# A change to a kernel

A Trainium2 kernel in raw Bass. Each change is traced through the code before it is run; then its result is given, and at the end why.

## The inputs

From the reference program:

~~~python
kernel_name = 'mk_flamingo_gated_d2_seqx_r8_421dc9'
~~~

The reference program's inputs, by name, type and shape:

~~~text
x: float32 [4, 256, 256]
ctx_1024: float32 [4, 256, 128]
mask_BxS2_bf1: bool [4, 256]
g_xattn: float32 [2]
g_ffn: float32 [2]
L0_xattn_in_proj_w: float32 [256, 128]
L0_xattn_conv_w: float32 [256, 1, 4]
L0_xattn_conv_b: float32 [256]
L0_xattn_x_proj_w: float32 [40, 256]
L0_xattn_dt_proj_w: float32 [256, 8]
L0_xattn_dt_proj_b: float32 [256]
L0_xattn_A_log: float32 [256, 16]
L0_xattn_D: float32 [256]
L0_ffn_gate_w: float32 [64, 256]
L0_ffn_wg: float32 [64, 256, 96]
L0_ffn_wu: float32 [64, 256, 96]
L0_ffn_wd: float32 [64, 96, 256]
L1_xattn_Wq: float32 [256, 2048]
L1_xattn_Wk: float32 [128, 1024]
L1_xattn_Wv: float32 [128, 1024]
L1_xattn_Wo: float32 [2048, 256]
L1_ffn_w1: float32 [1024, 256]
L1_ffn_b1: float32 [1024]
L1_ffn_ln_g: float32 [1024]
L1_ffn_ln_b: float32 [1024]
L1_ffn_w2: float32 [256, 1024]
L1_ffn_b2: float32 [256]
~~~

## The kernel

This version passes the check below. Parts that the changes do not touch are left out, as marked.

~~~python
from contextlib import ExitStack
import concourse.bass as bass
from concourse import mybir
ALU = mybir.AluOpType
ACT = mybir.ActivationFunctionType
AX = mybir.AxisListType
F32 = mybir.dt.float32
F32R = mybir.dt.float32r
BF16 = mybir.dt.bfloat16
I32 = mybir.dt.int32
U32 = mybir.dt.uint32
U8 = mybir.dt.uint8
P = 128
class Chain:
    def __init__(self, engine, sem):
        self.engine, self.sem, self.base, self.n = engine, sem, 0, 0
    def step(self, ins):
        self.n += 1
        ins.then_inc(self.sem, 1)
    def wait(self, back=0):
        self.engine.wait_ge(self.sem, self.base + self.n - back)
    def link(self, ins):
        self.step(ins)
        self.wait()
B, L, H, DM = 4, 256, 256, 128
NT = B * L // P
NS, NCONV, DTR = 16, 4, 8
DT = H // P
E, K, CAP, I = 64, 8, 64, 96
SLOTS = E * CAP
NH, NKV, DH = 16, 8, 128
FI = 1024
FT = FI // P
EPS = 1e-5
MAGIC = 12582912.0
GROUP = 4
RING = 4
NG = E // GROUP
NPAIR = E // 2
PAD = NCONV - 1
MASKED = -1e30
def build_program(nc, t, out):
    with ExitStack() as ctx:
        mamba_scope = ExitStack()
        def sb(name, shape, dt=F32, scope=ctx):
            return scope.enter_context(nc.sbuf_tensor(name, shape, dt))
        def sem(name):
            return ctx.enter_context(nc.semaphore(name))
        ps = ctx.enter_context(nc.psum_tensor("ps", [P, 8, 512], F32))
        xin = nc.dram_tensor("expert_in", (SLOTS, H), F32, kind="Internal").ap()
        eout = nc.dram_tensor("expert_out", (SLOTS + 1, H), F32, kind="Internal").ap()
        ident = sb("ident", [P, P])
        identb = sb("identb", [P, P], BF16)
        ones = sb("ones", [P, P])
        onesb = sb("onesb", [P, P], BF16)
        before = sb("before", [P, P], BF16)
        mhalf = sb("mhalf", [P, 8])
        x = sb("x", [P, NT, H])
        xn = sb("xn", [P, NT, H])
# ... lines 60 to 62 left out
        tg = sb("tg", [P, 4])
        stats = sb("stats", [P, NT, 6])
        mv = sb("mv", [P, NT, 2])
# ... lines 66 to 72 left out
        wgu = sb("wgu", [P, RING, 2, GROUP, 2 * I])
        wdn = sb("wdn", [P, RING, GROUP, H])
        gwT = sb("gwT", [P, 2, E])
        def msb(name, shape, dt=F32):
            return sb(name, shape, dt, mamba_scope)
# ... lines 78 to 129 left out
        w1T = sb("w1T", [P, 2, FI], BF16)
        w2T = sb("w2T", [P, FT, H], BF16)
        wmean = sb("wmean", [P, 2])
# ... lines 133 to 141 left out
        def psb(name, shape, dt=F32):
            return sb(name, shape, dt, prep_scope)
# ... lines 144 to 153 left out
        G = sb("G", [P, 2, K, H])
        xb = ebuf[:, 0:2 * H].rearrange("p (a h) -> p a h", a=2)
# ... lines 156 to 173 left out
        flat_a = wgu[:].rearrange("p a b c d -> p (a b c d)")
        flat_b = wdn[:].rearrange("p a b c -> p (a b c)")
        hbuf = flat_a[:, 0:2 * FI].rearrange("p (a n) -> p a n", a=2)
        sqbuf = flat_a[:, 2 * FI:3 * FI]
        lng, lnb, b1v = (flat_a[:, k * FI:(k + 1) * FI] for k in (3, 4, 5))
        b2v = flat_b[:, 0:H]
        xq = flat_b[:, H:2 * H].bitcast(BF16)[:, 0:H]
        xqT = flat_b[:, 2 * H:3 * H].bitcast(BF16)[:, 0:H]
        hq = flat_b[:, 3 * H:5 * H].bitcast(BF16)
        hqT = flat_b[:, 5 * H:7 * H].bitcast(BF16)
        yb = flat_b[:, 7 * H:9 * H].rearrange("p (a n) -> p a n", a=2)
        fs = sb("fs", [P, 16])
        d_ctx, d_win, d_small, d_x = sem("d_ctx"), sem("d_win"), sem("d_small"), sem("d_x")
        d_zero, d_attn, d_ffn = sem("d_zero"), sem("d_attn"), sem("d_ffn")
        d_w = [sem(f"d_w{k}") for k in range(RING)]
# ... lines 189 to 205 left out
        logits_ready, lsub_ready, pexp_ready = sem("logits_ready"), sem("lsub_ready"), sem("pexp_ready")
        chosen_ready, pos_ready, idx_ready = sem("chosen_ready"), sem("pos_ready"), sem("idx_ready")
        dve_steps, act_steps, pool_steps = sem("dve_steps"), sem("act_steps"), sem("pool_steps")
        d_out = [sem("d_out0"), sem("d_out1")]
        d_vec = sem("d_vec")
        d_xe = [sem(f"d_xe{k}") for k in range(4)]
        d_eo = [sem(f"d_eo{k}") for k in range(2)]
# ... lines 213 to 228 left out
        pT_in_psum, pT_hi, pT_ready = sem("pT_in_psum"), sem("pT_hi"), sem("pT_ready")
        av_done, o_hi, o_ready, o_added = sem("av_done"), sem("o_hi"), sem("o_ready"), sem("o_added")
        x3_ready = sem("x3_ready")
        f_ve, f_root, f_xn, f_sq = sem("f_ve"), sem("f_root"), sem("f_xn"), sem("f_sq")
        f_q, f_qT, f_qTr, f_h, f_hs, f_act = (sem("f_q"), sem("f_qT"), sem("f_qTr"), sem("f_h"), sem("f_hs"),
                                              sem("f_act"))
        f_hn, f_sq2, f_hq, f_hqT, f_hqTr, f_y, f_out = (sem("f_hn"), sem("f_sq2"), sem("f_hq"), sem("f_hqT"),
                                                        sem("f_hqTr"), sem("f_y"), sem("f_out"))
        mb_ready = sem("mb_ready")
        f_hs1, f_steps = sem("f_hs1"), sem("f_steps")
        comb_steps, ln_steps, inv_steps = sem("comb_steps"), sem("ln_steps"), sem("inv_steps")
        block = ctx.enter_context(nc.Block())
        def wait_count(engine, s, n):
            if not isinstance(n, int) or n > 0:
                engine.wait_ge(s, n)
        def bank(k):
            return ps[:, k, :]
        def cols(ap, a, b):
            return ap[:, a:b]
        @block.sync
        def _(sp_):
            dma = sp_.dma_start
            dma(ctx_tm[:], t["ctx_1024"].rearrange("b (c p) d -> p (b c) d", p=P)).then_inc(d_ctx, 16)
            with nc.allow_non_contiguous_dma(reason="a few hundred values"):
                dma(win[:], t["L0_xattn_in_proj_w"].rearrange("(t p) d -> p t d", p=P)).then_inc(d_win, 16)
                dma(convw[:], t["L0_xattn_conv_w"].rearrange("(t p) a k -> p t (a k)", p=P)).then_inc(d_win, 16)
                dma(xpw[:], t["L0_xattn_x_proj_w"]).then_inc(d_small, 16)
                dma(dtw[:], t["L0_xattn_dt_proj_w"].rearrange("(t p) r -> p t r", p=P)).then_inc(d_small, 16)
                dma(gw_nat[:], t["L0_ffn_gate_w"]).then_inc(d_small, 16)
                dma(convb[:], t["L0_xattn_conv_b"].rearrange("(t p) -> p t", p=P)).then_inc(d_small, 16)
                dma(dtb[:], t["L0_xattn_dt_proj_b"].rearrange("(t p) -> p t", p=P)).then_inc(d_small, 16)
                dma(dskip[:], t["L0_xattn_D"].rearrange("(t p) -> p t", p=P)).then_inc(d_small, 16)
                dma(alog[:], t["L0_xattn_A_log"].rearrange("(t p) n -> p t n", p=P)).then_inc(d_small, 16)
                dma(gates[:, 0:2], t["g_xattn"].partition_broadcast(P)).then_inc(d_small, 16)
                dma(gates[:, 2:4], t["g_ffn"].partition_broadcast(P)).then_inc(d_small, 16)
            dma(x[:], t["x"].rearrange("b (c p) h -> p (b c) h", p=P)).then_inc(d_x, 16)
            dma(mk8[:].rearrange("p b l -> p (b l)"),
                t["mask"].rearrange("b l -> (b l)").partition_broadcast(P)).then_inc(d_small, 16)
            sp_.wait_ge(zeros_ready, 1)
            for k in range(4):
                dma(xin[1024 * k:1024 * (k + 1)].rearrange("(p r) h -> p (r h)", p=P), zeros[:]).then_inc(d_zero, 16)
            dma(eout[SLOTS:SLOTS + 1], zeros[0:1, 0:H]).then_inc(d_zero, 16)
            def weights(group, slot, wait):
                if wait is not None:
                    sp_.wait_ge(down_done, wait)
                es = slice(group * GROUP, group * GROUP + GROUP) if isinstance(group, int) else \
                    bass.ds(group * GROUP, GROUP)
                for k, name in enumerate(("L0_ffn_wg", "L0_ffn_wu")):
                    dma(wgu[:, slot, k], t[name][es].rearrange("e (p j) i -> p e (j i)", j=2)).then_inc(d_w[slot], 16)
                dma(wdn[0:I, slot], t["L0_ffn_wd"][es].rearrange("e i h -> i e h")).then_inc(d_w[slot], 16)
            for g in range(RING):
                weights(g, g, None)
            sp_.wait_ge(idx_ready, 2)
            dma(wk, t["L1_xattn_Wk"]).then_inc(d_attn, 16)
            dma(wvv, t["L1_xattn_Wv"]).then_inc(d_attn, 16)
            dma(wq[:], t["L1_xattn_Wq"].rearrange("(j p) n -> p j n", p=P)).then_inc(d_attn, 16)
            dma(wo[:], t["L1_xattn_Wo"].rearrange("(h p) n -> p h n", p=P)).then_inc(d_attn, 16)
            dma(w1, t["L1_ffn_w1"].rearrange("(c p) h -> p c h", p=P)).then_inc(d_ffn, 16)
            sp_.wait_ge(kvT_in_psum, 4)
            dma(w2[:], t["L1_ffn_w2"].rearrange("(c p) n -> p c n", p=P)).then_inc(d_ffn, 16)
            sp_.wait_ge(d_scat[0], 16 * 32)
            sp_.wait_ge(d_scat[1], 16 * 32)
            sp_.wait_ge(wtern_ready, 1)
            def rows(p, j, wait):
                if wait is not None:
                    sp_.wait_ge(xeT_in_psum, wait)
                at = slice(P * p, P * p + P) if isinstance(p, int) else bass.ds(P * p, P)
                dma(xe[:, j % 4], xin[at]).then_inc(d_xe[j % 4], 16)
            for p in range(4):
                rows(p, p, None)
# ... lines 299 to 306 left out
            feed(NPAIR // 8 - 1, True)
            sp_.wait_ge(down_done, NPAIR)
            for dst, name in ((b1v, "L1_ffn_b1"), (lng, "L1_ffn_ln_g"), (lnb, "L1_ffn_ln_b"), (b2v, "L1_ffn_b2")):
                dma(dst, t[name].partition_broadcast(P)).then_inc(d_vec, 16)
            out_rows = out.rearrange("b (c p) h -> (b c) p h", p=P)
            def store(c, k):
                sp_.wait_ge(f_out, c + 1)
                dst = out_rows[c] if isinstance(c, int) else \
                    out_rows[bass.ds(c, 1)].rearrange("a p h -> (a p) h")
                dma(dst, yb[:, k, :]).then_inc(d_out[k], 16)
            with sp_.Fori(0, NT // 2) as r:
                for k in range(2):
                    store(2 * r + k, k)
            for k in range(2):
                sp_.wait_ge(d_out[k], 16 * (NT // 2))
                sp_.wait_ge(d_eo[k], 16 * (NPAIR // 2))
            sp_.wait_ge(d_zero, 80)
        @block.gpsimd
        def _(pool):
            chain = Chain(pool, pool_steps)
            nc.gpsimd.memset(ident[:], 0.0).then_inc(pool_steps, 1)
            nc.gpsimd.memset(ones[:], 1.0).then_inc(pool_steps, 1)
            nc.gpsimd.memset(onesb[:], 1.0).then_inc(pool_steps, 1)
            nc.gpsimd.memset(picks[:], 0.0).then_inc(pool_steps, 1)
            chain.n = 4
            chain.wait()
            chain.link(nc.gpsimd.affine_select(out=ident[:], in_=ident[:], compare_op=ALU.not_equal, fill=1.0, base=0,
                                               pattern=[[-1, P]], channel_multiplier=1))
            nc.gpsimd.tensor_copy(identb[:], ident[:]).then_inc(consts_ready, 1)
            nc.gpsimd.affine_select(out=before[:], in_=onesb[:], compare_op=ALU.is_gt, fill=0.0, base=0,
                                    pattern=[[1, P]], channel_multiplier=-1).then_inc(consts_ready, 1)
            nc.gpsimd.memset(mhalf[:], -0.5).then_inc(consts_ready, 1)
            for part in (0, 64, 96):
                chain.link(nc.gpsimd.affine_select(out=picks[:], in_=picks[:], compare_op=ALU.not_equal, fill=1.0,
                                                   base=-part, pattern=[[-1, 32]], channel_multiplier=1))
            nc.gpsimd.tensor_copy(sel[:], picks[:].unsqueeze(2).to_broadcast([P, 32, P])).then_inc(sel_ready, 1)
            nc.gpsimd.iota(iota_e[:], [[1, E]], base=0, channel_multiplier=0,
                           allow_small_or_imprecise_dtypes=True).then_inc(consts_ready, 1)
            nc.gpsimd.iota(iota_slot[:], [[CAP, E]], base=0, channel_multiplier=0,
                           allow_small_or_imprecise_dtypes=True).then_inc(consts_ready, 1)
            pool.wait_ge(consts_ready, 3)
            pool.wait_ge(ve_ready, 1)
            nc.gpsimd.tensor_tensor(rstd[:], ve[:], mhalf[:], ALU.pow).then_inc(rstd_ready, 1)
            pool.wait_ge(d_zero, 80)
            for hb in range(2):
                pool.wait_ge(ve_ready, 2 + hb)
                nc.gpsimd.tensor_tensor(rstd[:, 4 * hb:4 * hb + 4], ve[:, 4 * hb:4 * hb + 4], mhalf[:, 0:4],
                                        ALU.pow).then_inc(rstd_ready, 1)
                pool.wait_ge(idx_ready, hb + 1)
                pool.wait_ge(xn_ready, 4 * (hb + 1))
                for c in range(4 * hb, 4 * hb + 4):
                    for k in range(K):
                        nc.gpsimd.indirect_dma_start(
                            xin, bass.IndirectOffsetOnAxis(ap=idx_s[:, c * K + k:c * K + k + 1], axis=0),
                            xn[:, c, :], None, bounds_check=SLOTS - 1, oob_is_err=False).then_inc(d_scat[hb], 16)
            def put(p, j):
                pool.wait_ge(eo_ready, p + 1)
                at = slice(P * p, P * p + P) if isinstance(p, int) else bass.ds(P * p, P)
                pool.dma_start(eout[at], eo[:, j % 2]).then_inc(d_eo[j % 2], 16)
            with pool.Fori(0, NPAIR // 2) as r:
                for j in range(2):
                    put(2 * r + j, j)
            for k in range(2):
                pool.wait_ge(d_eo[k], 16 * (NPAIR // 2))
            pool.wait_ge(mn_ready, 2 * NKV)
            pool.wait_ge(wternT_ready, 4)
            def gather(b, cc, k):
                if cc == 0 and k == 0:
                    pool.wait_ge(idx_here, b + 1)
                    nc.gpsimd.tensor_tensor(spare_pool[:], mhalf[:, 0:2], mhalf[:, 0:2], ALU.mult)
                nc.gpsimd.indirect_dma_start(
# ... lines 378 to 380 left out
            def root3(b):
                pool.wait_ge(ve3_ready, b + 1)
                nc.gpsimd.tensor_tensor(rstd3[:], ve3[:], mhalf[:, 0:2], ALU.pow)\
                    .then_inc(rstd3_ready, 1)
            def normalise(b, h):
                i = NH * b + h
                pool.wait_ge(p_inv, i + 1)
                wait_count(pool, pT_in_psum, i - 1)
                nc.gpsimd.tensor_tensor(pn[:, h % 2], pr[:, h % 2],
                                        pinv[:, h % 2, :].unsqueeze(2).to_broadcast([P, 2, L]), ALU.mult)\
                    .then_inc(p_ready, 1)
            def attend(b, first, last):
                for h in range(NH):
                    if not last and h == 13:
                        root3(b + 1)
                    if not (first and h == 0):
                        normalise(b, h - 1)
                    if not last and h < K:
                        for k in range(2):
                            gather(b + 1, h // 4, 2 * (h % 4) + k)
                if last:
                    normalise(b, NH - 1)
# ... lines 403 to 407 left out
            with pool.Fori(1, B - 1) as b:
                attend(b, False, False)
            attend(B - 1, False, True)
            with pool.Fori(0, NT) as c:
                for k, at in enumerate((0, 1, 2, 1)):
                    pool.wait_ge(f_ve, 4 * c + k + 1)
                    nc.gpsimd.tensor_tensor(fs[:, 4 + at:5 + at], fs[:, at:at + 1], mhalf[:, 0:1], ALU.pow)\
                        .then_inc(f_root, 1)
        @block.scalar
        def _(act):
            chain = Chain(act, act_steps)
            A = nc.scalar.activation
# ... lines 420 to 424 left out
            for d in range(DT):
                act.wait_ge(winT_in_psum, d + 1)
                A(winT[:, d], bank(2 + d).rearrange("p (k e) -> p k e", k=NCONV), ACT.Copy).then_inc(winT_ready, 1)
            act.wait_ge(d_small, 160)
            for d in range(DT):
# ... lines 430 to 437 left out
            last.then_inc(sz_ready, 1)
            A(tg[:], gates[:], ACT.Tanh).then_inc(tg_ready, 1)
            A(amat[:], alog[:], ACT.Exp).then_inc(a_exp, 1)
            for d in range(DT):
# ... lines 442 to 488 left out
            def turn(p, j):
                act.wait_ge(xeT_in_psum, p + 1)
                if not isinstance(p, int) or p > 1:
                    act.wait_ge(gu_done, p - 1)
                A(xeT[:, j % 2].rearrange("p a b -> p (a b)"), bank(j % 2)[:, 0:2 * P], ACT.Copy).then_inc(xeT_ready, 1)
# ... lines 494 to 510 left out
            def context_high(b):
                wait_count(act, s_done, NH * b)
                A(cT[0][:], ctxT[:, bass.ds(b, 1), PAD:].rearrange("p a l -> p (a l)"), ACT.Copy).then_inc(c_hi, 1)
            def context_rows_high(b):
                wait_count(act, av_done, NH * b)
                A(cS[0][:], ctx_tm[:, bass.ds(2 * b, 2), :], ACT.Copy).then_inc(cs_hi, 1)
            def norm_high(b):
                act.wait_ge(xnT3_in_psum, b + 1)
                A(xnT3[0][:].rearrange("p a b -> p (a b)"), bank(0), ACT.Copy).then_inc(xnT3_hi, 1)
            def keep_x2(b):
                act.wait_ge(combined, 2 * b + 2)
                A(x[:, bass.ds(2 * b, 2), :], xb, ACT.Copy).then_inc(x2_kept, 1)
            def q_high(b, h):
                i = NH * b + h
                act.wait_ge(q_done, i + 1)
                wait_count(act, s_done, i - 1)
                A(qT[0][:, h % 2], bank(0)[:, 0:L], ACT.Copy).then_inc(q_hi, 1)
            def exps(b, h):
                i = NH * b + h
# ... lines 530 to 535 left out
            def pT_high(b, h):
                i = NH * b + h
                act.wait_ge(pT_in_psum, i + 1)
                wait_count(act, av_done, i - 1)
                A(pT[0][:, h % 2].rearrange("p a b -> p (a b)"), bank(3 + h % 2), ACT.Copy).then_inc(pT_hi, 1)
            def o_high(b, h):
                i = NH * b + h
                act.wait_ge(av_done, i + 1)
                wait_count(act, o_added, i - 1)
                A(oT[0][:, h % 2], bank(5)[:, 0:L], ACT.Copy).then_inc(o_hi, 1)
            def attend(b, first, last):
                for h in range(NH + 3 if last else NH):
                    if h == NH - 2 and not last:
                        norm_high(b + 1)
                    if h == 3 and not first:
                        context_rows_high(b)
                    if not (first and h < 2) and h < NH + 2:
                        pT_high(b, h - 2)
                    if h == NH - 1 and not last:
                        context_high(b + 1)
                    if not (first and h < 3):
                        o_high(b, h - 3)
                    if not (last and h + 2 >= NH):
                        q_high(b, h + 2)
                    if h < NH:
                        exps(b, h)
                    if h == NH - 3 and not last:
                        keep_x2(b + 1)
# ... lines 564 to 570 left out
            with act.Fori(1, B - 1) as b:
                attend(b, False, False)
            attend(B - 1, False, True)
            def ffn(c, k):
                act.wait_ge(f_xn, c + 1)
                A(sqbuf[:, 0:H], xn[:, k, :], ACT.Square, accum_out=fs[:, 8:9]).then_inc(f_sq, 1)
                act.wait_ge(f_qT, c + 1)
                A(xqT, bank(0).bitcast(BF16)[:, 0:H], ACT.Copy).then_inc(f_qTr, 1)
                act.wait_ge(f_h, c + 1)
                A(hbuf[:, k, :], hbuf[:, k, :], ACT.Silu).then_inc(f_hs, 1)
                act.wait_ge(f_hs, c + 1)
                A(hbuf[:, k, :], hbuf[:, k, :], ACT.Gelu).then_inc(f_act, 1)
                act.wait_ge(f_hn, c + 1)
                A(sqbuf, hbuf[:, k, :], ACT.Square, accum_out=fs[:, 9:10]).then_inc(f_sq2, 1)
                act.wait_ge(f_hqT, c + 1)
                A(hqT, bank(3).bitcast(BF16), ACT.Copy).then_inc(f_hqTr, 1)
            with act.Fori(0, NT // 2) as r:
                for k in range(2):
                    ffn(2 * r + k, k)
        @block.tensor
        def _(pe):
            pe.wait_ge(consts_ready, 1)
# ... lines 593 to 783 left out
            def mm3(o, lhs, rhs, start, stop):
                pe.matmul(o, lhs[0], rhs[0], start=start, stop=False)
                pe.matmul(o, lhs[0], rhs[1], start=False, stop=False)
                return pe.matmul(o, lhs[1], rhs[0], start=False, stop=stop)
# ... lines 788 to 845 left out
            def attend(b, first, last):
                for h in range(NH + 4 if last else NH):
                    if h == NH - 2 and not last:
                        turn_xn3(b + 1)
                    if not (first and h < 2) and h < NH + 2:
                        turn_p(b, h - 2)
                    if h < NH:
                        scores(b, h)
                    if not (first and h < 3) and h < NH + 3:
                        values(b, h - 3)
                    if not (last and h + 2 >= NH):
                        queries(b, h + 2)
                    if not (first and h < 4):
                        project(b, h - 4)
# ... lines 860 to 863 left out
            with pe.Fori(1, B - 1) as b:
                attend(b, False, False)
            attend(B - 1, False, True)
            def ffn(c):
                pe.wait_ge(f_q, c + 1)
                for j in range(2):
                    last = pe.transpose(bank(0).bitcast(BF16)[:, P * j:P * j + P], xq[:, P * j:P * j + P], identb[:])
                last.then_inc(f_qT, 1)
                pe.wait_ge(f_qTr, c + 1)
                for n in range(2):
                    for j in range(2):
                        last = pe.matmul(bank(1 + n), xqT[:, P * j:P * j + P], w1T[:, j, 512 * n:512 * n + 512],
                                         start=(j == 0), stop=(j == 1))
                last.then_inc(f_hs1, 1)
                pe.wait_ge(f_hq, c + 1)
                for j in range(FT):
                    last = pe.transpose(bank(3).bitcast(BF16)[:, P * j:P * j + P], hq[:, P * j:P * j + P], identb[:])
                last.then_inc(f_hqT, 1)
                pe.wait_ge(f_hqTr, c + 1)
                for j in range(FT):
                    last = pe.matmul(ps[:, 4, 0:H], hqT[:, P * j:P * j + P], w2T[:, j, :],
                                     start=(j == 0), stop=(j == FT - 1))
                last.then_inc(f_y, 1)
            pe.wait_ge(x3_ready, B)
            with pe.Fori(0, NT) as c:
                ffn(c)
        @block.vector
        def _(dve):
            V = nc.vector
# ... lines 893 to 921 left out
            chain.wait()
            V.tensor_scalar(ve[:], mv[:, :, 1], EPS, None, ALU.add).then_inc(ve_ready, 1)
            dve.wait_ge(rstd_ready, 1)
            V.scalar_tensor_tensor(nmr[:], mv[:, :, 0], -1.0, rstd[:], ALU.mult, ALU.mult).then_inc(nmr_ready, 1)
            dve.wait_ge(xdbl_done, 2)
            xdbl = ps[:, 4:6, :].rearrange("p a b -> p (a b)")
# ... lines 928 to 934 left out
            dve.wait_ge(a_exp, 1)
            V.tensor_scalar(amat[:], amat[:], -1.0, None, ALU.mult).then_inc(a_ready, 1)
            for d in range(DT):
                dve.wait_ge(sp_exp, d + 1)
# ... lines 939 to 1105 left out
            def hold():
                V.memset(spare[:, 0:1], 0.0)
# ... lines 1108 to 1135 left out
            def next_indices(b):
                V.tensor_copy(idx_b[:], idx_g[:, bass.ds(2 * b * K, 2 * K)]).then_inc(idx_here, 1)
# ... lines 1138 to 1147 left out
            def low(dst, src, hi, s):
                V.tensor_tensor(dst, src, hi.bitcast(F32), ALU.subtract).then_inc(s, 1)
            def batch_mask(b):
                wait_count(dve, s_masked, NH * b)
                V.tensor_copy(mb[:], mbias[:, bass.ds(b, 1), :].rearrange("p a l -> p (a l)")).then_inc(mb_ready, 1)
            def context_low(b):
                dve.wait_ge(c_hi, b + 1)
                low(cT[1][:], ctxT[:, bass.ds(b, 1), PAD:].rearrange("p a l -> p (a l)"), cT[0][:], c_ready)
# ... lines 1156 to 1207 left out
            def attend(b, first, last):
                if not last:
                    next_indices(b + 1)
                for h in range(NH + 3 if last else NH):
                    if h == NH - 2 and not last:
                        norm_low(b + 1)
                    if h == 3 and not first:
                        context_rows_low(b)
                    if h == 4 and not first:
                        add_attention(b - 1)
                    if not (first and h < 1) and h < NH + 1:
                        inverse(b, h - 1)
                    if not (first and h < 2) and h < NH + 2:
                        pT_low(b, h - 2)
                    if h < NH:
                        masked(b, h)
                    if h == NH - 1 and not last:
                        batch_mask(b + 1)
                        context_low(b + 1)
                    if not (first and h < 3):
                        o_low(b, h - 3)
                    if not (last and h + 2 >= NH):
                        q_low(b, h + 2)
                    if 5 <= h < 13 and not last:
                        for k in range(2):
                            add_choice(b + 1, (h - 5) // 4, 2 * ((h - 5) % 4) + k)
                    if h in (9, 12) and not last:
                        add_experts(b + 1, h // 12)
                    if h == 13 and not last:
                        norm3(b + 1)
                if last:
                    add_attention(b)
# ... lines 1240 to 1257 left out
            dve.wait_ge(xnT3_in_psum, B)
            dve.wait_ge(d_vec, 64)
            chain.link(V.tensor_scalar(wmean[:], wmean[:], 1.0 / 127.0, None, ALU.mult))
            def quantise(link, src, dst, root, amax, which):
                link(V.tensor_scalar(fs[:, 12:13], amax, root, 1e-5, ALU.mult, ALU.max))
                link(V.reciprocal(fs[:, 10:11], fs[:, 12:13]))
                link(V.tensor_scalar(fs[:, 10:11], fs[:, 10:11], 127.0, None, ALU.mult))
                link(V.tensor_scalar(fs[:, 11:12], fs[:, 12:13], wmean[:, which:which + 1], None, ALU.mult))
                link(V.tensor_scalar(src, src, root, fs[:, 10:11], ALU.mult, ALU.mult))
                link(V.tensor_scalar(src, src, MAGIC, MAGIC, ALU.add, ALU.subtract))
                return V.tensor_scalar(dst, src, 127.0, -128.0, ALU.min, ALU.max)
            def ffn(c, k):
                per = 23
                n = [0]
                def link(ins):
                    n[0] += 1
                    ins.then_inc(f_steps, 1)
                    dve.wait_ge(f_steps, per * c + n[0])
                xc = x[:, bass.ds(c, 1), :].rearrange("p a h -> p (a h)")
                xf = xb[:, k, :]
                link(V.tensor_copy(xf, xc))
                link(V.bn_stats(stats[:, 0, :], xf))
                hold()
                link(V.bn_aggr(mv[:, 0, :], stats[:, 0, :]))
                V.tensor_scalar(fs[:, 0:1], mv[:, 0, 1:2], EPS, None, ALU.add).then_inc(f_ve, 1)
                dve.wait_ge(f_root, 4 * c + 1)
                V.tensor_scalar(xn[:, k, :], xf, mv[:, 0, 0:1], fs[:, 4:5], ALU.subtract, ALU.mult).then_inc(f_xn, 1)
                dve.wait_ge(f_xn, c + 1)
                link(V.tensor_reduce(fs[:, 13:14], xn[:, k, :], AX.X, ALU.max, apply_absolute_value=True))
                dve.wait_ge(f_sq, c + 1)
                V.tensor_scalar(fs[:, 1:2], fs[:, 8:9], 1.0 / H, EPS, ALU.mult, ALU.add).then_inc(f_ve, 1)
                dve.wait_ge(f_root, 4 * c + 2)
                quantise(link, xn[:, k, :], xq, fs[:, 5:6], fs[:, 13:14], 0).then_inc(f_q, 1)
                dve.wait_ge(f_hs1, c + 1)
                for j in range(2):
                    last = V.scalar_tensor_tensor(hbuf[:, k, 512 * j:512 * j + 512], bank(1 + j), fs[:, 11:12],
                                                  b1v[:, 512 * j:512 * j + 512], ALU.mult, ALU.add)
                last.then_inc(f_h, 1)
                dve.wait_ge(f_act, c + 1)
                for j in range(2):
                    link(V.bn_stats(stats[:, j, :], hbuf[:, k, 512 * j:512 * j + 512]))
                hold()
                link(V.bn_aggr(mv[:, 1, :], stats[:, 0:2, :].rearrange("p a b -> p (a b)")))
                V.tensor_scalar(fs[:, 2:3], mv[:, 1, 1:2], EPS, None, ALU.add).then_inc(f_ve, 1)
                dve.wait_ge(f_root, 4 * c + 3)
                link(V.tensor_scalar(hbuf[:, k, :], hbuf[:, k, :], mv[:, 1, 0:1], fs[:, 6:7], ALU.subtract, ALU.mult))
                link(V.tensor_tensor(hbuf[:, k, :], hbuf[:, k, :], lng, ALU.mult))
                V.tensor_tensor(hbuf[:, k, :], hbuf[:, k, :], lnb, ALU.add).then_inc(f_hn, 1)
                dve.wait_ge(f_hn, c + 1)
                link(V.tensor_reduce(fs[:, 13:14], hbuf[:, k, :], AX.X, ALU.max, apply_absolute_value=True))
                dve.wait_ge(f_sq2, c + 1)
                V.tensor_scalar(fs[:, 1:2], fs[:, 9:10], 1.0 / FI, EPS, ALU.mult, ALU.add).then_inc(f_ve, 1)
                dve.wait_ge(f_root, 4 * c + 4)
                quantise(link, hbuf[:, k, :], hq, fs[:, 5:6], fs[:, 13:14], 1).then_inc(f_hq, 1)
                dve.wait_ge(f_y, c + 1)
                if not isinstance(c, int) or c > 1:
                    dve.wait_ge(d_out[k], 8 * (c - k))
                link(V.scalar_tensor_tensor(yb[:, k, :], ps[:, 4, 0:H], fs[:, 11:12], b2v, ALU.mult, ALU.add))
                V.scalar_tensor_tensor(yb[:, k, :], yb[:, k, :], tg[:, 3:4], xf, ALU.mult, ALU.add).then_inc(f_out, 1)
                assert n[0] == per, n[0]
            for k in range(2):
                ffn(k, k)
            with dve.Fori(1, NT // 2) as r:
                for k in range(2):
                    ffn(2 * r + k, k)
def kernel(**inputs):
    import numpy as np
    import concourse.bacc as bacc
    from concourse.bass_utils import run_bass_kernel_spmd
    nc = bacc.Bacc("TRN2", target_bir_lowering=False, num_devices=1)
    arrays, tensors = {}, {}
    for name, value in inputs.items():
        a = np.ascontiguousarray(value)
        key = "mask" if name == "mask_BxS2_bf1" else name
        if key == "mask":
            a = a.view(np.uint8)
        arrays[f"in_{key}"] = a
        tensors[key] = nc.dram_tensor(f"in_{key}", a.shape, mybir.dt.from_np(a.dtype), kind="ExternalInput").ap()
    out = nc.dram_tensor("out_0", (B, L, H), F32, kind="ExternalOutput").ap()
    build_program(nc, tensors, out)
    r = run_bass_kernel_spmd(nc, [arrays], core_ids=[0])
    return r.results[0]["out_0"]
~~~

## The check

Each version is built for the chip and then run in the instruction-level simulator with its race detector on. The run must end, and the outputs must be finite and agree with the reference within bounds. A version can fail by a data race, a semaphore race, a deadlock, NaN or inf, wrong values, a read of memory that it has not written, or a refusal by the build. The simulator fills memory that was never written with NaN and refuses most reads of bytes that still belong to an earlier tile.

## Change 1, to the kernel above

~~~diff
--- before.py
+++ after.py
@@ -174,15 +174,21 @@
         flat_a = wgu[:].rearrange("p a b c d -> p (a b c d)")
         flat_b = wdn[:].rearrange("p a b c -> p (a b c)")
         hbuf = flat_a[:, 0:2 * FI].rearrange("p (a n) -> p a n", a=2)
-        sqbuf = flat_a[:, 2 * FI:3 * FI]
-        lng, lnb, b1v = (flat_a[:, k * FI:(k + 1) * FI] for k in (3, 4, 5))
+        lng, lnb, b1v = (flat_a[:, k * FI:(k + 1) * FI] for k in (2, 3, 4))
         b2v = flat_b[:, 0:H]
-        xq = flat_b[:, H:2 * H].bitcast(BF16)[:, 0:H]
-        xqT = flat_b[:, 2 * H:3 * H].bitcast(BF16)[:, 0:H]
-        hq = flat_b[:, 3 * H:5 * H].bitcast(BF16)
-        hqT = flat_b[:, 5 * H:7 * H].bitcast(BF16)
-        yb = flat_b[:, 7 * H:9 * H].rearrange("p (a n) -> p a n", a=2)
-        fs = sb("fs", [P, 16])
+        xq = flat_b[:, H:2 * H].bitcast(BF16)
+        xqT = flat_b[:, 2 * H:3 * H].bitcast(BF16)
+        hq = flat_b[:, 3 * H:7 * H].bitcast(BF16)
+        hqT = flat_b[:, 7 * H:11 * H].bitcast(BF16)
+        yb = flat_b[:, 11 * H:13 * H].rearrange("p (a n) -> p a n", a=2)
+        fve = sb("fve", [P, 2, 2])
+        frt = sb("frt", [P, 2, 2])
+        fms = sb("fms", [P, 2, 2])
+        frm = sb("frm", [P, 2, 2])
+        famax = sb("famax", [P, 2, 2])
+        fqs = sb("fqs", [P, 2, 2])
+        fback = sb("fback", [P, 2, 2])
+        fsq = sb("fsq", [P, 2])
         d_ctx, d_win, d_small, d_x = sem("d_ctx"), sem("d_win"), sem("d_small"), sem("d_x")
         d_zero, d_attn, d_ffn = sem("d_zero"), sem("d_attn"), sem("d_ffn")
         d_w = [sem(f"d_w{k}") for k in range(RING)]
@@ -206,7 +212,7 @@
         logits_ready, lsub_ready, pexp_ready = sem("logits_ready"), sem("lsub_ready"), sem("pexp_ready")
         chosen_ready, pos_ready, idx_ready = sem("chosen_ready"), sem("pos_ready"), sem("idx_ready")
         dve_steps, act_steps, pool_steps = sem("dve_steps"), sem("act_steps"), sem("pool_steps")
-        d_out = [sem("d_out0"), sem("d_out1")]
+        d_out = sem("d_out")
         d_vec = sem("d_vec")
         d_xe = [sem(f"d_xe{k}") for k in range(4)]
         d_eo = [sem(f"d_eo{k}") for k in range(2)]
@@ -229,13 +235,16 @@
         pT_in_psum, pT_hi, pT_ready = sem("pT_in_psum"), sem("pT_hi"), sem("pT_ready")
         av_done, o_hi, o_ready, o_added = sem("av_done"), sem("o_hi"), sem("o_ready"), sem("o_added")
         x3_ready = sem("x3_ready")
-        f_ve, f_root, f_xn, f_sq = sem("f_ve"), sem("f_root"), sem("f_xn"), sem("f_sq")
-        f_q, f_qT, f_qTr, f_h, f_hs, f_act = (sem("f_q"), sem("f_qT"), sem("f_qTr"), sem("f_h"), sem("f_hs"),
-                                              sem("f_act"))
-        f_hn, f_sq2, f_hq, f_hqT, f_hqTr, f_y, f_out = (sem("f_hn"), sem("f_sq2"), sem("f_hq"), sem("f_hqT"),
-                                                        sem("f_hqTr"), sem("f_y"), sem("f_out"))
+        f_var = [sem("f_var0"), sem("f_var1")]
+        f_root = [sem("f_root0"), sem("f_root1")]
+        f_rms = [sem("f_rms0"), sem("f_rms1")]
+        f_rms_root = [sem("f_rms_root0"), sem("f_rms_root1")]
+        f_q, f_qT_in_psum, f_qT, f_h_done = sem("f_q"), sem("f_qT_in_psum"), sem("f_qT"), sem("f_h_done")
+        f_h, f_silu, f_act, f_hn, f_sq = sem("f_h"), sem("f_silu"), sem("f_act"), sem("f_hn"), sem("f_sq")
+        f_hq, f_hqT_in_psum, f_hqT, f_y, f_out = (sem("f_hq"), sem("f_hqT_in_psum"), sem("f_hqT"), sem("f_y"),
+                                                  sem("f_out"))
         mb_ready = sem("mb_ready")
-        f_hs1, f_steps = sem("f_hs1"), sem("f_steps")
+        f_front, f_back, f_end = sem("f_front"), sem("f_back"), sem("f_end")
         comb_steps, ln_steps, inv_steps = sem("comb_steps"), sem("ln_steps"), sem("inv_steps")
         block = ctx.enter_context(nc.Block())
         def wait_count(engine, s, n):
@@ -308,17 +317,12 @@
             sp_.wait_ge(down_done, NPAIR)
             for dst, name in ((b1v, "L1_ffn_b1"), (lng, "L1_ffn_ln_g"), (lnb, "L1_ffn_ln_b"), (b2v, "L1_ffn_b2")):
                 dma(dst, t[name].partition_broadcast(P)).then_inc(d_vec, 16)
-            out_rows = out.rearrange("b (c p) h -> (b c) p h", p=P)
-            def store(c, k):
-                sp_.wait_ge(f_out, c + 1)
-                dst = out_rows[c] if isinstance(c, int) else \
-                    out_rows[bass.ds(c, 1)].rearrange("a p h -> (a p) h")
-                dma(dst, yb[:, k, :]).then_inc(d_out[k], 16)
-            with sp_.Fori(0, NT // 2) as r:
-                for k in range(2):
-                    store(2 * r + k, k)
+            out_rows = out.rearrange("b (c p) h -> b p c h", p=P)
+            with sp_.Fori(0, B) as b:
+                sp_.wait_ge(f_out, b + 1)
+                dma(out_rows[bass.ds(b, 1)].rearrange("a p c h -> (a p) c h"), yb).then_inc(d_out, 16)
+            sp_.wait_ge(d_out, 16 * B)
             for k in range(2):
-                sp_.wait_ge(d_out[k], 16 * (NT // 2))
                 sp_.wait_ge(d_eo[k], 16 * (NPAIR // 2))
             sp_.wait_ge(d_zero, 80)
         @block.gpsimd
@@ -408,11 +412,16 @@
             with pool.Fori(1, B - 1) as b:
                 attend(b, False, False)
             attend(B - 1, False, True)
-            with pool.Fori(0, NT) as c:
-                for k, at in enumerate((0, 1, 2, 1)):
-                    pool.wait_ge(f_ve, 4 * c + k + 1)
-                    nc.gpsimd.tensor_tensor(fs[:, 4 + at:5 + at], fs[:, at:at + 1], mhalf[:, 0:1], ALU.pow)\
-                        .then_inc(f_root, 1)
+            def roots(b, which):
+                for here, src, done, dst in ((f_var, fve, f_root, frt), (f_rms, fms, f_rms_root, frm)):
+                    pool.wait_ge(here[which], b + 1)
+                    nc.gpsimd.tensor_tensor(dst[:, which, :], src[:, which, :], mhalf[:, 0:2], ALU.pow)\
+                        .then_inc(done[which], 1)
+            roots(0, 0)
+            with pool.Fori(0, B - 1) as b:
+                roots(b + 1, 0)
+                roots(b, 1)
+            roots(B - 1, 1)
         @block.scalar
         def _(act):
             chain = Chain(act, act_steps)
@@ -571,22 +580,30 @@
             with act.Fori(1, B - 1) as b:
                 attend(b, False, False)
             attend(B - 1, False, True)
-            def ffn(c, k):
-                act.wait_ge(f_xn, c + 1)
-                A(sqbuf[:, 0:H], xn[:, k, :], ACT.Square, accum_out=fs[:, 8:9]).then_inc(f_sq, 1)
-                act.wait_ge(f_qT, c + 1)
-                A(xqT, bank(0).bitcast(BF16)[:, 0:H], ACT.Copy).then_inc(f_qTr, 1)
-                act.wait_ge(f_h, c + 1)
-                A(hbuf[:, k, :], hbuf[:, k, :], ACT.Silu).then_inc(f_hs, 1)
-                act.wait_ge(f_hs, c + 1)
-                A(hbuf[:, k, :], hbuf[:, k, :], ACT.Gelu).then_inc(f_act, 1)
-                act.wait_ge(f_hn, c + 1)
-                A(sqbuf, hbuf[:, k, :], ACT.Square, accum_out=fs[:, 9:10]).then_inc(f_sq2, 1)
-                act.wait_ge(f_hqT, c + 1)
-                A(hqT, bank(3).bitcast(BF16), ACT.Copy).then_inc(f_hqTr, 1)
-            with act.Fori(0, NT // 2) as r:
-                for k in range(2):
-                    ffn(2 * r + k, k)
+            def gelu_silu(b):
+                act.wait_ge(f_h, b + 1)
+                for k in range(2):
+                    A(hbuf[:, k, :], hbuf[:, k, :], ACT.Silu).then_inc(f_silu, 1)
+                for k in range(2):
+                    act.wait_ge(f_silu, 2 * b + k + 1)
+                    A(hbuf[:, k, :], hbuf[:, k, :], ACT.Gelu).then_inc(f_act, 1)
+            def turned(b):
+                act.wait_ge(f_qT_in_psum, b + 1)
+                A(xqT, bank(0).bitcast(BF16)[:, 0:2 * H], ACT.Copy).then_inc(f_qT, 1)
+            def squares(b):
+                for k in range(2):
+                    act.wait_ge(f_hn, 2 * b + k + 1)
+                    A(G[:, k, 0:FI // H, :].rearrange("p a h -> p (a h)"), hbuf[:, k, :], ACT.Square, accum_out=fsq[:, k:k + 1]).then_inc(f_sq, 1)
+                for k in range(2):
+                    act.wait_ge(f_hqT_in_psum, 2 * b + k + 1)
+                    A(hqT[:, FI * k:FI * k + FI], bank(5 + k).bitcast(BF16), ACT.Copy).then_inc(f_hqT, 1)
+            turned(0)
+            gelu_silu(0)
+            with act.Fori(0, B - 1) as b:
+                turned(b + 1)
+                squares(b)
+                gelu_silu(b + 1)
+            squares(B - 1)
         @block.tensor
         def _(pe):
             pe.wait_ge(consts_ready, 1)
@@ -864,29 +881,40 @@
             with pe.Fori(1, B - 1) as b:
                 attend(b, False, False)
             attend(B - 1, False, True)
-            def ffn(c):
-                pe.wait_ge(f_q, c + 1)
-                for j in range(2):
-                    last = pe.transpose(bank(0).bitcast(BF16)[:, P * j:P * j + P], xq[:, P * j:P * j + P], identb[:])
-                last.then_inc(f_qT, 1)
-                pe.wait_ge(f_qTr, c + 1)
-                for n in range(2):
+            def into(b):
+                pe.wait_ge(f_q, b + 1)
+                for k in range(2):
                     for j in range(2):
-                        last = pe.matmul(bank(1 + n), xqT[:, P * j:P * j + P], w1T[:, j, 512 * n:512 * n + 512],
-                                         start=(j == 0), stop=(j == 1))
-                last.then_inc(f_hs1, 1)
-                pe.wait_ge(f_hq, c + 1)
-                for j in range(FT):
-                    last = pe.transpose(bank(3).bitcast(BF16)[:, P * j:P * j + P], hq[:, P * j:P * j + P], identb[:])
-                last.then_inc(f_hqT, 1)
-                pe.wait_ge(f_hqTr, c + 1)
-                for j in range(FT):
-                    last = pe.matmul(ps[:, 4, 0:H], hqT[:, P * j:P * j + P], w2T[:, j, :],
-                                     start=(j == 0), stop=(j == FT - 1))
+                        last = pe.transpose(bank(0).bitcast(BF16)[:, H * k + P * j:H * k + P * j + P],
+                                            xq[:, H * k + P * j:H * k + P * j + P], identb[:])
+                last.then_inc(f_qT_in_psum, 1)
+                pe.wait_ge(f_qT, b + 1)
+                for k in range(2):
+                    for n in range(2):
+                        for j in range(2):
+                            last = pe.matmul(bank(1 + 2 * k + n), xqT[:, H * k + P * j:H * k + P * j + P],
+                                             w1T[:, j, 512 * n:512 * n + 512], start=(j == 0), stop=(j == 1))
+                last.then_inc(f_h_done, 1)
+            def out_of(b):
+                for k in range(2):
+                    pe.wait_ge(f_hq, 2 * b + k + 1)
+                    for j in range(FT):
+                        at = FI * k + P * j
+                        last = pe.transpose(bank(5 + k).bitcast(BF16)[:, P * j:P * j + P], hq[:, at:at + P], identb[:])
+                    last.then_inc(f_hqT_in_psum, 1)
+                for k in range(2):
+                    pe.wait_ge(f_hqT, 2 * b + k + 1)
+                    for j in range(FT):
+                        at = FI * k + P * j
+                        last = pe.matmul(ps[:, 7, H * k:H * k + H], hqT[:, at:at + P], w2T[:, j, :],
+                                         start=(j == 0), stop=(j == FT - 1))
                 last.then_inc(f_y, 1)
             pe.wait_ge(x3_ready, B)
-            with pe.Fori(0, NT) as c:
-                ffn(c)
+            into(0)
+            with pe.Fori(0, B - 1) as b:
+                into(b + 1)
+                out_of(b)
+            out_of(B - 1)
         @block.vector
         def _(dve):
             V = nc.vector
@@ -1258,68 +1286,123 @@
             dve.wait_ge(xnT3_in_psum, B)
             dve.wait_ge(d_vec, 64)
             chain.link(V.tensor_scalar(wmean[:], wmean[:], 1.0 / 127.0, None, ALU.mult))
-            def quantise(link, src, dst, root, amax, which):
-                link(V.tensor_scalar(fs[:, 12:13], amax, root, 1e-5, ALU.mult, ALU.max))
-                link(V.reciprocal(fs[:, 10:11], fs[:, 12:13]))
-                link(V.tensor_scalar(fs[:, 10:11], fs[:, 10:11], 127.0, None, ALU.mult))
-                link(V.tensor_scalar(fs[:, 11:12], fs[:, 12:13], wmean[:, which:which + 1], None, ALU.mult))
-                link(V.tensor_scalar(src, src, root, fs[:, 10:11], ALU.mult, ALU.mult))
-                link(V.tensor_scalar(src, src, MAGIC, MAGIC, ALU.add, ALU.subtract))
-                return V.tensor_scalar(dst, src, 127.0, -128.0, ALU.min, ALU.max)
-            def ffn(c, k):
-                per = 23
+            def steps_of(s, per, b):
                 n = [0]
-                def link(ins):
+                def step(ins):
                     n[0] += 1
-                    ins.then_inc(f_steps, 1)
-                    dve.wait_ge(f_steps, per * c + n[0])
-                xc = x[:, bass.ds(c, 1), :].rearrange("p a h -> p (a h)")
-                xf = xb[:, k, :]
-                link(V.tensor_copy(xf, xc))
-                link(V.bn_stats(stats[:, 0, :], xf))
+                    assert n[0] <= per
+                    ins.then_inc(s, 1)
+                def sync():
+                    dve.wait_ge(s, per * b + n[0])
+                return step, sync
+            def scales(step, sync, w):
+                step(V.tensor_tensor(famax[:, w, :], famax[:, w, :], frm[:, w, :], ALU.mult))
+                sync()
+                step(V.tensor_scalar(famax[:, w, :], famax[:, w, :], 1e-5, None, ALU.max))
+                sync()
+                step(V.reciprocal(fqs[:, w, :], famax[:, w, :]))
+                step(V.tensor_scalar(fback[:, w, :], famax[:, w, :], wmean[:, w:w + 1], None, ALU.mult))
+                sync()
+                step(V.scalar_tensor_tensor(fqs[:, w, :], fqs[:, w, :], 127.0, frm[:, w, :], ALU.mult, ALU.mult))
+                sync()
+            def front(b):
+                step, sync = steps_of(f_front, 17, b)
+                step(V.tensor_copy(xb, x[:, bass.ds(2 * b, 2), :]))
+                sync()
+                for k in range(2):
+                    step(V.bn_stats(stats[:, k, :], xb[:, k, :]))
+                sync()
                 hold()
-                link(V.bn_aggr(mv[:, 0, :], stats[:, 0, :]))
-                V.tensor_scalar(fs[:, 0:1], mv[:, 0, 1:2], EPS, None, ALU.add).then_inc(f_ve, 1)
-                dve.wait_ge(f_root, 4 * c + 1)
-                V.tensor_scalar(xn[:, k, :], xf, mv[:, 0, 0:1], fs[:, 4:5], ALU.subtract, ALU.mult).then_inc(f_xn, 1)
-                dve.wait_ge(f_xn, c + 1)
-                link(V.tensor_reduce(fs[:, 13:14], xn[:, k, :], AX.X, ALU.max, apply_absolute_value=True))
-                dve.wait_ge(f_sq, c + 1)
-                V.tensor_scalar(fs[:, 1:2], fs[:, 8:9], 1.0 / H, EPS, ALU.mult, ALU.add).then_inc(f_ve, 1)
-                dve.wait_ge(f_root, 4 * c + 2)
-                quantise(link, xn[:, k, :], xq, fs[:, 5:6], fs[:, 13:14], 0).then_inc(f_q, 1)
-                dve.wait_ge(f_hs1, c + 1)
-                for j in range(2):
-                    last = V.scalar_tensor_tensor(hbuf[:, k, 512 * j:512 * j + 512], bank(1 + j), fs[:, 11:12],
-                                                  b1v[:, 512 * j:512 * j + 512], ALU.mult, ALU.add)
+                for k in range(2):
+                    step(V.bn_aggr(mv[:, k, :], stats[:, k, :]))
+                sync()
+                V.tensor_scalar(fve[:, 0, :], mv[:, 0:2, 1], EPS, None, ALU.add).then_inc(f_var[0], 1)
+                dve.wait_ge(f_root[0], b + 1)
+                for k in range(2):
+                    step(V.tensor_scalar(xn[:, k, :], xb[:, k, :], mv[:, k, 0:1], frt[:, 0, k:k + 1],
+                                         ALU.subtract, ALU.mult))
+                step(V.tensor_tensor(fms[:, 0, :], mv[:, 0:2, 1], frt[:, 0, :], ALU.mult))
+                sync()
+                step(V.tensor_tensor(fms[:, 0, :], fms[:, 0, :], frt[:, 0, :], ALU.mult))
+                sync()
+                V.tensor_scalar(fms[:, 0, :], fms[:, 0, :], EPS, None, ALU.add).then_inc(f_rms[0], 1)
+                step(V.tensor_reduce(famax[:, 0, :], xn[:, 0:2, :], AX.X, ALU.max, apply_absolute_value=True))
+                sync()
+                dve.wait_ge(f_rms_root[0], b + 1)
+                scales(step, sync, 0)
+                for k in range(2):
+                    last = V.tensor_scalar(xn[:, k, :], xn[:, k, :], fqs[:, 0, k:k + 1], MAGIC, ALU.mult, ALU.add)
+                step(last)
+                sync()
+                flat = xn[:, 0:2, :].rearrange("p a h -> p (a h)")
+                step(V.tensor_scalar(flat, flat, MAGIC, 127.0, ALU.subtract, ALU.min))
+                sync()
+                V.tensor_scalar(xq, flat, -128.0, None, ALU.max).then_inc(f_q, 1)
+            def hidden(b):
+                dve.wait_ge(f_h_done, b + 1)
+                wait_count(dve, f_hq, 2 * b)
+                for k in range(2):
+                    for j in range(2):
+                        last = V.scalar_tensor_tensor(hbuf[:, k, 512 * j:512 * j + 512], bank(1 + 2 * k + j),
+                                                      fback[:, 0, k:k + 1], b1v[:, 512 * j:512 * j + 512],
+                                                      ALU.mult, ALU.add)
                 last.then_inc(f_h, 1)
-                dve.wait_ge(f_act, c + 1)
-                for j in range(2):
-                    link(V.bn_stats(stats[:, j, :], hbuf[:, k, 512 * j:512 * j + 512]))
+            def back(b):
+                step, sync = steps_of(f_back, 17, b)
+                for k in range(2):
+                    dve.wait_ge(f_act, 2 * b + k + 1)
+                    for j in range(2):
+                        step(V.bn_stats(stats[:, 2 + 2 * k + j, :], hbuf[:, k, 512 * j:512 * j + 512]))
+                sync()
                 hold()
-                link(V.bn_aggr(mv[:, 1, :], stats[:, 0:2, :].rearrange("p a b -> p (a b)")))
-                V.tensor_scalar(fs[:, 2:3], mv[:, 1, 1:2], EPS, None, ALU.add).then_inc(f_ve, 1)
-                dve.wait_ge(f_root, 4 * c + 3)
-                link(V.tensor_scalar(hbuf[:, k, :], hbuf[:, k, :], mv[:, 1, 0:1], fs[:, 6:7], ALU.subtract, ALU.mult))
-                link(V.tensor_tensor(hbuf[:, k, :], hbuf[:, k, :], lng, ALU.mult))
-                V.tensor_tensor(hbuf[:, k, :], hbuf[:, k, :], lnb, ALU.add).then_inc(f_hn, 1)
-                dve.wait_ge(f_hn, c + 1)
-                link(V.tensor_reduce(fs[:, 13:14], hbuf[:, k, :], AX.X, ALU.max, apply_absolute_value=True))
-                dve.wait_ge(f_sq2, c + 1)
-                V.tensor_scalar(fs[:, 1:2], fs[:, 9:10], 1.0 / FI, EPS, ALU.mult, ALU.add).then_inc(f_ve, 1)
-                dve.wait_ge(f_root, 4 * c + 4)
-                quantise(link, hbuf[:, k, :], hq, fs[:, 5:6], fs[:, 13:14], 1).then_inc(f_hq, 1)
-                dve.wait_ge(f_y, c + 1)
-                if not isinstance(c, int) or c > 1:
-                    dve.wait_ge(d_out[k], 8 * (c - k))
-                link(V.scalar_tensor_tensor(yb[:, k, :], ps[:, 4, 0:H], fs[:, 11:12], b2v, ALU.mult, ALU.add))
-                V.scalar_tensor_tensor(yb[:, k, :], yb[:, k, :], tg[:, 3:4], xf, ALU.mult, ALU.add).then_inc(f_out, 1)
-                assert n[0] == per, n[0]
-            for k in range(2):
-                ffn(k, k)
-            with dve.Fori(1, NT // 2) as r:
-                for k in range(2):
-                    ffn(2 * r + k, k)
+                for k in range(2):
+                    step(V.bn_aggr(mv[:, 2 + k, :], stats[:, 2 + 2 * k:4 + 2 * k, :].rearrange("p a b -> p (a b)")))
+                sync()
+                V.tensor_scalar(fve[:, 1, :], mv[:, 2:4, 1], EPS, None, ALU.add).then_inc(f_var[1], 1)
+                for k in range(2):
+                    step(V.scalar_tensor_tensor(hbuf[:, k, :], hbuf[:, k, :], mv[:, 2 + k, 0:1], lng,
+                                                ALU.subtract, ALU.mult))
+                dve.wait_ge(f_root[1], b + 1)
+                sync()
+                for k in range(2):
+                    V.scalar_tensor_tensor(hbuf[:, k, :], hbuf[:, k, :], frt[:, 1, k:k + 1], lnb,
+                                           ALU.mult, ALU.add).then_inc(f_hn, 1)
+                dve.wait_ge(f_hn, 2 * b + 2)
+                step(V.tensor_reduce(famax[:, 1, :], hbuf[:], AX.X, ALU.max, apply_absolute_value=True))
+                dve.wait_ge(f_sq, 2 * b + 2)
+                V.tensor_scalar(fms[:, 1, :], fsq[:], 1.0 / FI, EPS, ALU.mult, ALU.add).then_inc(f_rms[1], 1)
+                dve.wait_ge(f_rms_root[1], b + 1)
+                sync()
+                scales(step, sync, 1)
+                for k in range(2):
+                    last = V.tensor_scalar(hbuf[:, k, :], hbuf[:, k, :], fqs[:, 1, k:k + 1], MAGIC, ALU.mult, ALU.add)
+                step(last)
+                sync()
+                for k in range(2):
+                    step(V.tensor_scalar(hbuf[:, k, :], hbuf[:, k, :], MAGIC, 127.0, ALU.subtract, ALU.min))
+                    sync()
+                    V.tensor_scalar(hq[:, FI * k:FI * k + FI], hbuf[:, k, :], -128.0, None, ALU.max)                        .then_inc(f_hq, 1)
+            def finish(b):
+                dve.wait_ge(f_y, b + 1)
+                wait_count(dve, d_out, 16 * b)
+                for k in range(2):
+                    last = V.scalar_tensor_tensor(yb[:, k, :], ps[:, 7, H * k:H * k + H], fback[:, 1, k:k + 1], b2v,
+                                                  ALU.mult, ALU.add)
+                last.then_inc(f_end, 1)
+                dve.wait_ge(f_end, b + 1)
+                V.scalar_tensor_tensor(yb, yb, tg[:, 3:4], x[:, bass.ds(2 * b, 2), :], ALU.mult, ALU.add)                    .then_inc(f_out, 1)
+            def turn(b):
+                front(b + 1)
+                back(b)
+                hidden(b + 1)
+                finish(b)
+            front(0)
+            hidden(0)
+            turn(0)
+            with dve.Fori(1, B - 1) as b:
+                turn(b)
+            back(B - 1)
+            finish(B - 1)
 def kernel(**inputs):
     import numpy as np
     import concourse.bacc as bacc
~~~

### Trace

1. Hunks in diff order.
 - Layout: `lng, lnb, b1v` move to flat_a slots 2, 3, 4 of `FI` floats each; `sqbuf` goes; `xq`, `xqT`, `hq`, `hqT` widen in flat_b and `yb` moves; `fs` is replaced by seven `[P,2,2]` tiles and `fsq`.
 - Semaphores: one `d_out`; new `f_var`, `f_root`, `f_rms`, `f_rms_root` pairs, `f_front`, `f_back`, `f_end` and others.
 - Sync: one store per batch b, two chunks each.
 - Pool: `roots(b, which)`, skewed loop.
 - ACT: `turned`, `gelu_silu`, `squares`, skewed; scratch goes to `G`.
 - PE: `into` on banks 0 to 4, `out_of` on banks 5, 6, 7.
 - DVE: `front`, `hidden`, `back`, `finish`, `turn`.

2. Extents. `wgu` holds 4*2*4*192 = 6144 floats; the highest use is 5*1024 = 5120. `wdn` holds 4*4*256 = 4096 = 16H; `yb` ends at 13H. `xq` is 256 floats, so 512 BF16 for two chunks of 256. `hq` is 4H = 1024 floats = 2048 BF16, matching `FI * k + FI` up to 2048. `stats` has 8 rows, rows 0 to 5 used; `mv` rows 0 to 3. The small tiles grow from 64 to 120 bytes. All fit their parents.

3. Do the early vector DMAs now hit something live at flat_a 2048 to 3071? They wait for `down_done` at NPAIR, and the expert weights feed `gate_up` and `down` on PE before that. Lines 156 to 173, where other aliases may stand, are left out, so nothing can be claimed from them. Among printed names only the FFN uses that range.

4. Store shape: `out.rearrange("b (c p) h -> b p c h", p=P)` is [4,128,2,256]. `out_rows[bass.ds(b, 1)].rearrange("a p c h -> (a p) c h")` merges a size-1 dim of stride 65536 with p (128 of stride 256, span 32768). Is that merge refused, being non-contiguous? The kernel already merges `ctxT[:, bass.ds(b, 1), PAD:]` as "p a l -> p (a l)", where PAD cuts the row so that the stride of a is not the run of l either. A size-1 dim is therefore mergeable. Source `yb` is [128,2,256] and the shapes agree; row 2b+c goes to token c*128+p.

5. Store reuse. DMA b is issued after `f_out` reaches b+1. `finish(b)` does `wait_count(dve, d_out, 16 * b)`: none at b=0, 16 at b=1, 48 at b=3. DMA b cannot start before `finish(b)`, so only b DMAs can have contributed, and the Trainium skill's warning about two DMAs in flight on one semaphore does not bite: full counts only, one in flight.

6. DVE counts. `front`: copy 1, bn_stats 3, aggr 5, xn 7, two fms 9, reduce 10, `scales` 15, magic 16, subtract 17. `back`: bn_stats 4, aggr 6, subtract-times-lng 8, reduce 9, `scales` 14, magic 15, two subtracts 17. Both equal `per`=17, so `per * b + n[0]` is exact for each trip: front(3) starts from 51.

7. Order across engines. DVE: front0, hidden0, [front1, back0, hidden1, finish0], trips b=1 and 2, back3, finish3. Pool: roots(0,0), then (1,0),(0,1),(2,0),(1,1),(3,0),(2,1), then (3,1); this is DVE's order of `f_var`/`f_rms`. ACT: turned0, gelu0, [turned1, squares0, gelu1] and so on. PE: into0, [into1, out0] and so on.
 Does anything circle in trip 0? front1 gives `f_q`=2; PE transposes; ACT, having finished gelu0 (`f_h`=1 from hidden0), copies in turned1; PE raises `f_h_done`=2. back0 needs `f_act`=2, met; squares0 needs `f_hn`, given by back0; back0 gets `f_sq`=2 and gives `f_hq`=2; out0 transposes, ACT copies, `f_y`=1. hidden1 and finish0 then proceed. Last trip: out3 and squares3 follow back3, and nothing is left waiting.

8. PSUM. Bank 0: into(b+1) rewrites it after PE itself waited `f_qT` for ACT's read. Banks 1 to 4: into(b+1) waits `f_q`=b+2, from front(b+1), behind hidden(b)'s reads in the strict FIFO that the Trainium skill's PSUM page gives VectorE. Banks 5 and 6: out(b-1) waited for both ACT copies. Bank 7: out(b) waits `f_hq`, which back(b) gives after finish(b-1).
 Does the k=1 `start` on bank 7 spoil k=0? The Trainium skill's PSUM page says `first_mm` clears bits and not data; k=0's group is closed, so its 256 columns stay. At entry, `x3_ready` at B covers attention's reads where printed; `turn_p`, `values`, `project`, `add_attention` are left out.

9. SBUF reuse. `xq`: front(b+1) follows hidden(b), which waited `f_h_done` behind the transposes. `xqT`: turned(b+1) waits on transposes that PE issues after the matmuls reading it; PE completes these in program order. `hq`: back(b) follows finish(b-1)'s `f_y`. `hqT`: ACT waits `f_hqT_in_psum` 2b+1, behind out(b-1). `hbuf`: hidden(b+1) follows `f_sq`=2b+2, and `gelu_silu(b+1)` follows `f_h`. front(b+1) runs beside gelu(b) but touches only `xb`, `xn`, and rows 0 and 1 of `stats` and `mv`.

10. Small tiles. `fve`, `fms` are rewritten only after the matching root semaphore of the previous b. Pool's `frt[:,0]` for b+1 waits `f_var`=b+2, later than front(b)'s reads. `fback[:,0]` is read by hidden(b) before front(b+1) rewrites it; `fback[:,1]` by finish(b) before back(b+1). `fsq` is read before the next `f_hn`. Every first read has a writer: Pool for `frt`, `frm`; ACT's `accum_out` for `fsq`; DVE for the rest.

11. Same-engine reads. `step(last)` after a k loop signals only k=1, while the next instruction reads both halves. DVE's queue is FIFO, so k=0 ended before k=1, and the sync covers both. xn writes are steps 6 and 7, covered by the sync at step 8. `scales` syncs before each dependent read.

12. `G` as scratch: `G[:, k, 0:FI // H, :]` is 4*256 = 1024 contiguous floats, matching `hbuf[:, k, :]`. Gathers write G and `add_choice` (left out) consumes it on DVE; ACT writes G only after `f_hn`, a later DVE instruction. No later reader of G is printed.

13. Arithmetic. The mean square of xn is taken as var*rstd*rstd, equal to the mean of ((x-mean)*rstd)^2. The layer norm becomes (h-mean)*g, then *root+b, the same value. Quantisation multiplies by (127/amax)*root instead of two products; only last-bit rounding differs, which may move a rare value by one level. Adding MAGIC stores the rounded sum in FP32, and the next instruction subtracts it, then min 127 and max -128. `finish` reads x directly, the same values as `xb`.

14. Operands. Pool touches only SBUF; `mhalf[:, 0:2]` matches [P,2]. bn_stats take 256 or 512 elements as before. DVE has one PSUM input per instruction. Matmuls are 512 or 256 columns within a bank.

15. No fault was found. The riskiest new access is the bank 1 to 4 overwrite by into(b+1); `pe.wait_ge(f_q, b + 1)` behind `hidden` closes it. The remaining doubt is the unseen aliases and rounding flips. The forecast is a pass.

Verdict before the run: it passes the check (chance of passing: 85 in 100).

### Result

The version passed the check.

## Why change 1 passed

A near version failed with a data race:

~~~text
RaceCondition: Single-core race (core 0)
WRITE(wgu) without proper synchronization with prior op READ(wgu) which is DVE instruction #1301, but this WRITE is only synchronized with DVE instructions through #1300.
Prior Instruction I-7022 : DVE TensorScalarPtr wait:S[f_back]>=17 out=[dt.bfloat16@wdn_set+2560:[[8192, 128], [1, 1024]]] in=[dt.float32@wgu_set+1024:[[6144, 128], [1, 1024]], -128] op0=AluOpType.max reverse0=False op1=AluOpType.bypass reverse1=False apply_transpose=False is_tensor_scalar_addr=False is_scalar_tensor_tensor=False is_tensor_tensor_scan=False negate_second_output=False  update:S[f_hq]++1
[cut]
~~~

From that version to this one:

~~~diff
--- before.py
+++ after.py
@@ -1341,4 +1341,5 @@
             def hidden(b):
                 dve.wait_ge(f_h_done, b + 1)
+                wait_count(dve, f_hq, 2 * b)
                 for k in range(2):
                     for j in range(2):
~~~

The easiest place to break is reuse of `hbuf`. `back(b)` last reads it in `V.tensor_scalar(hq[:, FI * k:FI * k + FI], hbuf[:, k, :], -128.0, None, ALU.max)`. In `turn`, `hidden(b + 1)` comes next on the same engine and overwrites `hbuf`. `wait_count(dve, f_hq, 2 * b)`, called with b+1, waits for 2b+2: exactly the two increments that those two reads of `back(b)` make.

The near version lacks only that line. Its message names the k=1 read: input `wgu_set+1024`, output `wdn_set+2560` (the second half of `hq`), wait `S[f_back]>=17`, update `S[f_hq]++1`. That is the first batch. The writer is not named; it is likely `hidden(1)`'s write of `hbuf[:, 1, ...]`, ordered only through DVE #1300 and not #1301.

The other waits cannot stand in. `f_sq` covers ACT's squares, the last `sync()` of `back` covers the subtract step, and `f_h_done` comes from `into(b + 1)`, which PE issues before `out_of(b)` waits on `f_hq`.

The rule comes from the message: a DVE write after a DVE read needs an established order, and queue position alone did not count. The near version on a chip: not run.

The trace in hindsight. The forecast was right, but the deciding hazard was closed with the wrong line. Step 9: "`hbuf`: hidden(b+1) follows `f_sq`=2b+2" is false as the closure: `f_sq` ends only ACT's squares. DVE then reads `hbuf` again, last in the two `ALU.max` instructions, which `f_hq` at 2b+2 covers. Step 9 is also too narrow in saying that front(b+1) "touches only `xb`, `xn`, and rows 0 and 1 of `stats` and `mv`": it writes `xq` and the index-0 parts of `fve`, `fms`, `famax`, `fqs` and `fback` as well, though `gelu_silu(b)` touches only `hbuf`, so no hazard follows. Step 15: "The riskiest new access is the bank 1 to 4 overwrite" is false: it was the `hbuf` overwrite, the one the near run raced on; the trace never quotes `wait_count(dve, f_hq, 2 * b)`.

The recounts of 17 steps, 5120 and 120 bytes hold; `S[f_back]>=17` agrees. Steps 3, 8 and 12 rested partly on left-out lines. The pass settles, for the check, the store rearrange, unseen aliases and rounding.

To carry over. When a loop is skewed so that one batch's first write to a buffer directly follows the previous batch's last read on the same Vector queue, find a semaphore wait covering that very last read, not an earlier reader on another engine.
